# A change to a kernel

A Trainium2 kernel in raw Bass. Each change is traced through the code before it is run; then its result is given, and at the end why.

## The inputs

From the reference program:

~~~python
kernel_name = 'mk_seq_postln_d1_jaxref_r8_45ca34'
_drawn_inputs = setup_inputs
def setup_inputs(seed: int=0):
    np.random.seed(seed)
    _w = jnp.asarray
    def _L0_attn_setup():
        import jax, jax.numpy as jnp
        import numpy as np
        D_MODEL = 128
        NUM_HEADS = 16
        D_HEAD = D_MODEL // NUM_HEADS
        LAMBDA_INIT = 0.8
        EPS = 1e-05
        B, N = (4, 128)
        key = jax.random.key(seed)
        ks = jax.random.split(key, 10)
        w_scale = 1.0 / np.sqrt(D_MODEL)
        d2 = 2 * D_HEAD * NUM_HEADS
        return {'X': jax.random.normal(ks[0], (B, N, D_MODEL), jnp.float32), 'Wq': jax.random.normal(ks[1], (d2, D_MODEL), jnp.float32) * w_scale, 'Wk': jax.random.normal(ks[2], (d2, D_MODEL), jnp.float32) * w_scale, 'Wv': jax.random.normal(ks[3], (d2, D_MODEL), jnp.float32) * w_scale, 'Wo': jax.random.normal(ks[4], (D_MODEL, d2), jnp.float32) * w_scale, 'lq1': jax.random.normal(ks[5], (NUM_HEADS, D_HEAD), jnp.float32), 'lk1': jax.random.normal(ks[6], (NUM_HEADS, D_HEAD), jnp.float32), 'lq2': jax.random.normal(ks[7], (NUM_HEADS, D_HEAD), jnp.float32), 'lk2': jax.random.normal(ks[8], (NUM_HEADS, D_HEAD), jnp.float32), 'rms_scale': jnp.ones((2 * D_HEAD,), jnp.float32)}
    _L0_attn_in = _L0_attn_setup()
    def _L0_ffn_setup():
        import jax, jax.numpy as jnp
        import numpy as np
        key = jax.random.key(seed)
        k0, k1, k2, k3 = jax.random.split(key, 4)
        B, S, D, F, E = (8, 256, 128, 256, 8)
        x = jax.random.normal(k0, (B, S, D), dtype=jnp.float32)
        Wg = jax.random.normal(k1, (D, E), dtype=jnp.float32) * 0.02
        W1 = jax.random.normal(k2, (E, D, F), dtype=jnp.float32) * 0.02
        W2 = jax.random.normal(k3, (E, F, D), dtype=jnp.float32) * 0.02
        return {'x': x, 'Wg': Wg, 'W1': W1, 'W2': W2}
    _L0_ffn_in = _L0_ffn_setup()
    _d = {'L0_attn_X': _L0_attn_in['X'], 'L0_attn_Wq': _L0_attn_in['Wq'], 'L0_attn_Wk': _L0_attn_in['Wk'], 'L0_attn_Wv': _L0_attn_in['Wv'], 'L0_attn_Wo': _L0_attn_in['Wo'], 'L0_attn_lq1': _L0_attn_in['lq1'], 'L0_attn_lk1': _L0_attn_in['lk1'], 'L0_attn_lq2': _L0_attn_in['lq2'], 'L0_attn_lk2': _L0_attn_in['lk2'], 'L0_attn_rms_scale': _L0_attn_in['rms_scale'], 'L0_ffn_Wg': _L0_ffn_in['Wg'], 'L0_ffn_W1': _L0_ffn_in['W1'], 'L0_ffn_W2': _L0_ffn_in['W2']}
    _x0 = _d['L0_attn_X']
    _d['L0_attn_X'] = jax.random.normal(jax.random.fold_in(jax.random.key(seed), 1), (2, 1024, 128), dtype=_x0.dtype)
    del _x0
    return _d
def setup_inputs(seed=0):
    import zlib
    import numpy as np
    out = dict(_drawn_inputs(seed))
    spreads = {'L0_attn_rms_scale': (1.0, 0.2)}
    factors = {'L0_ffn_Wg': 8.0, 'L0_ffn_W1': 8.0, 'L0_ffn_W2': 8.0}
    for name, (base, spread) in spreads.items():
        noise = np.random.default_rng([zlib.crc32(name.encode()), seed]).standard_normal(out[name].shape)
        drawn = base * np.exp(spread * noise) if base else spread * noise
        out[name] = jnp.asarray(drawn.astype(out[name].dtype))
    for name, factor in factors.items():
        out[name] = (out[name] * factor).astype(out[name].dtype)
    return out
~~~

## The kernel

This version passes the check below. Parts that the changes do not touch are left out, as marked.

~~~python
from contextlib import ExitStack
import concourse.bass as bass
from concourse import mybir
ALU = mybir.AluOpType
ACT = mybir.ActivationFunctionType
AX = mybir.AxisListType
F32 = mybir.dt.float32
BF16 = mybir.dt.bfloat16
I32 = mybir.dt.int32
B, N, D = 2, 1024, 128
H, DH = 16, 8
E, F = 8, 256
T = B * N
CAP = T // E
LAMBDA_INIT, EPS = 0.8, 1e-5
SCALE = float(DH) ** -0.5
P = 128
BANK = 512
NT = N // P
TT = T // P
MAPS = 4
GB = 2 * H // MAPS
G = B * GB
ROWS = 9 * DH
SROWS = ROWS + 2
NBUF = 3
NRING = 4
NRING_B = 3
NSLOT = 6
COLS = 4
MAX_TILES = [7, 6, 4, 5, 0, 3, 1, 2]
FIRST_TILES = [3, 0, 1, 2, 7, 6, 4, 5]
SHIFT_LAG = 6
PIECE = 256
LEAD, LAG = 0.3, 0.26
FAR = 1 << 40
def spans(lo, hi):
    out = []
    while lo < hi:
        end = min(hi, (lo // BANK + 1) * BANK)
        out.append((lo, end))
        lo = end
    return out
LOAD_INC = 6 * 16
N_SMALL = P // (2 * DH) + 9
N_QK = B * 2 * 2 * 2
N_FIRST_QK = 4
N_EARLY_QK = 5
N_PROJ = N_QK + TT
PROJ_BANKS = 4
PROJ_FIRST = 9
PROJ_EVERY = 2
PROJ_ORDER = list(range(PROJ_FIRST)) + [i + d for i in range(PROJ_FIRST, N_QK) for d in (0, N_QK - PROJ_FIRST)] + list(range(2 * N_QK - PROJ_FIRST, N_PROJ))
STORED = [range(N_FIRST_QK), range(N_FIRST_QK, 6), range(6, 11), range(11, N_QK)]
SLOT_STORES = {1: 1, 2: 2, 4: 3}
WARM = 9
N_BITS = 30
SEARCH = N_BITS // 2
QUADS = TT // 4
HALF_Q = QUADS // B
N_HID = E * 2 * QUADS
Y_SOON = 3
Y_BLOCKS = [(4 * q, 4 * q + 4) for q in range(QUADS - 1)] + [(TT - 4, TT - 1), (TT - 1, TT)]
Y_UNITS = [(j, e) for j in range(len(Y_BLOCKS)) for e in range(E)]
Y_BANKS = [3, 4, 0, 5, 6, 7]
def max_units(tiles):
    out = []
    for i in tiles:
        for n, (a, z) in enumerate(spans(0, P * (i + 1))):
            maps = max(1, 1 << (BANK // (z - a)).bit_length() - 1)
            out += [(i, n, c, c + min(maps, MAPS), a, z) for c in range(0, MAPS, min(maps, MAPS))]
    return out
def holds_diagonal(unit):
    return unit[-1] > P * unit[0]
TILES = [(0, s) for s in range(NT // 2)] + [(1, s) for s in range(NT)]
NTILE = len(TILES)
def tile_span(j):
    half, s = TILES[j]
    return max(P * s, BANK * half), BANK * (half + 1)
def masked(j):
    return tile_span(j)[0] == P * TILES[j][1]
def tile_of(unit):
    return TILES.index((unit[3] // BANK, unit[0]))
def score_units(j):
    a, z = tile_span(j)
    maps = min(MAPS, max(1, 1 << (BANK // (z - a)).bit_length() - 1))
    return [(TILES[j][1], c, c + maps, a, z) for c in range(0, MAPS, maps)]
def pieces(j):
    a, z = tile_span(j)
    step_by = PIECE if TILES[j][1] else BANK
    return [(lo, min(lo + step_by, z)) for lo in range(a, z, step_by)]
def width(unit):
    return (unit[-1] - unit[-2]) * (unit[-3] - unit[-4])
MAX_ITEMS = [max_units(MAX_TILES if g else FIRST_TILES) for g in range(G)]
N_SCORE = [len(score_units(j)) for j in range(NTILE)]
# ... lines 96 to 132 left out
    def dense_step():
        nonlocal dve
        name, q = steps.pop(0)
        dve = max(dve, now + fill) + {"heads": 1300, "project": 2150, "x1": 650, "logits": 250}[name]
        dense_at[name, q] = dve + 100
        if (name, q) == ("project", HALF_Q - 1):
            dve += 2500
            for k in range(HALF_Q):
                dve += 1250
                dense_at["normal", k] = dve + 100
    def dense_ready():
        name, q = steps[0]
        if name == "heads":
            return dense_at.get(("heads", q - 1) if q else ("begin", 0), FAR)
        if name == "project":
            return max(dense_at["heads", q], dense_at["project", q - 1] if q else 0)
        return dense_at["normal" if name == "x1" else "x1", q]
# ... lines 150 to 164 left out
    def after_mask():
        nonlocal pool
        if stages and stages[0][0] <= pool:
            _, g, k = stages.pop(0)
            pool += (1060, 850, 735)[k]
            pool_order.append(("norm", g, k))
            if k < 2:
                stages.insert(0, (pool + 100, g, k + 1))
# ... lines 173 to 193 left out
    def flush_copies(start):
        nonlocal act
        while copies and copies[0][0] <= start:
            at, g, half = copies.pop(0)
            act = max(act, at) + 477
            act_order.append(("copy", g, half))
            copied[g, half] = act + 130
            if half:
                outs.extend([(act + 130 + wake, g, 0), (act + 130 + wake, g, 1)])
# ... lines 203 to 295 left out
PE_ORDER, DVE_ORDER, ACT_ORDER, POOL_ORDER = plan()
A_PLACE, A_LAST, B_THROUGH, B_OUT = {}, {}, {}, {}
# ... lines 298 to 320 left out
def build(nc, X, XT, WqT, WkT, WvT, WoT, lq1, lk1, lq2, lk2, rms, Wg, W1, W2, c_ident, c_causal, c_same, c_before,
          c_weight, c_step, out):
    parts_dram = nc.dram_tensor("parts", (2, 3, G * MAPS * DH, N), BF16).ap()
    first_dram = nc.dram_tensor("first", (3, 2, 2, MAPS * DH, BANK), BF16).ap()
    ctx = ExitStack()
    with ctx:
        def sb(name, shape, dt=F32):
            return ctx.enter_context(nc.sbuf_tensor(name, shape, dt))
        def sem(name):
            return ctx.enter_context(nc.semaphore(name))
        x_tok = sb("x_tok", [P, TT, D])
        xT = sb("xT", [P, T])
# ... lines 333 to 341 left out
        before = sb("before", [P, P])
# ... lines 343 to 354 left out
        def operand(whole, first, g, rows, c, a, z):
            if g:
                return whole[g % NBUF][0:rows, c, a:z]
            at = (a // BANK * MAPS + c) * BANK
            return first[0:rows, at + a % BANK:at + a % BANK + z - a]
        p_at = NBUF * nq
        probs = [arena[:, p_at + k * nq // 2:p_at + (k + 1) * nq // 2].rearrange("p (c n) -> p c n", c=MAPS) for k in range(NSLOT)]
        group_sb = a_b[:, 2 * nq:2 * nq + 3 * BANK].rearrange("p (r n) -> p r n", r=3)
# ... lines 363 to 366 left out
        rest = sb("rest", [P, 2, BANK])
# ... lines 368 to 415 left out
        width = GB * NT * 2 * 2 * DH
        sq_at, tok_at, oct_at = (2048, v_at), (NBUF * 2048 + 2048, v_at + width), (2 * 2048, late_at)
        o_tok = [arena[:, at:at + width].rearrange("p (t g h d) -> p t g h d", t=NT, g=GB, h=2) for at in tok_at]
        ocT = [arena[:, at:at + width].rearrange("p (q t a n) -> p q t a n", q=HALF_Q, t=4, a=2) for at in oct_at]
        y = o_all[:, 0:8, :, :, :].rearrange("p g t h d -> p (g t h d)").rearrange("p (t d) -> p t d", d=D)
        bank = [ctx.enter_context(nc.psum_tensor(f"bank{i}", [P, BANK], F32)) for i in range(8)]
        ring_a, ring_b, pv = bank[0:4], bank[4:7], bank[7]
        s_x = sem("s_x")
        s_wk = sem("s_wk")
        s_xrest = sem("s_xrest")
        s_warm = sem("s_warm")
        s_first = [sem(f"s_first{r}") for r in range(3)]
        s_half = [sem(f"s_half{h}") for h in range(2)]
        s_nlam = sem("s_nlam")
        s_x2 = sem("s_x2")
        s_masks = sem("s_masks")
        s_lam = sem("s_lam")
        s_w = sem("s_w")
        s_const = sem("s_const")
        s_pool_const = sem("s_pool_const")
        s_proj = sem("s_proj")
        s_gproj = sem("s_gproj")
        s_hi = sem("s_hi")
        s_rest = sem("s_rest")
        s_mid = sem("s_mid")
        s_lo = sem("s_lo")
        s_block = sem("s_block")
        s_brest = sem("s_brest")
# ... lines 444 to 482 left out
        s_selt = sem("s_selt")
        s_sel = sem("s_sel")
        s_gate = sem("s_gate")
        s_hid = sem("s_hid")
        s_gelu = sem("s_gelu")
        s_y = sem("s_y")
        s_yacc = sem("s_yacc")
        s_var = sem("s_var")
        s_std = sem("s_std")
        s_final = sem("s_final")
        s_out = sem("s_out")
        block = ctx.enter_context(nc.Block())
        def proj_bank(i):
            return bank[NRING + PROJ_ORDER.index(i) % PROJ_BANKS]
        def heads_bank(q):
            return 3 if q == 3 else 0
        def project_bank(q):
            return 0 if q == 3 else 2
        def x1_bank(q):
            return q % HALF_Q + q // HALF_Q
        def logits_bank(q):
            return 2 + q // HALF_Q
        def first_q_rows(h, r):
            rows, at, width, part = slice(3 * r * DH, 3 * (r + 1) * DH), h * MAPS * BANK, MAPS * BANK, 4 * MAPS * DH * BANK
            src = bass.AP(first_dram.tensor, r * part + h * DH * width, [[width, DH], [0, 3], [1, width]])
            return first_q[rows, at:at + width], src
        def first_k_rows(h, r):
            rows, at, width, part = slice(3 * r * DH, 3 * (r + 1) * DH), h * MAPS * BANK, MAPS * BANK, 4 * MAPS * DH * BANK
            src = bass.AP(first_dram.tensor, (2 + h) * DH * width, [[width, DH], [part, 3], [1, width]])
            return first_k[rows, at:at + width], src
        @block.sync
        def _(sp):
            sp.dma_start(xT[:, 0:BANK], XT[:, 0:BANK]).then_inc(s_x, 16)
            sp.dma_start(wq[:, :], WqT).then_inc(s_x, 16)
            sp.dma_start(xT[:, BANK:N], XT[:, BANK:N]).then_inc(s_xrest, 16)
            sp.wait_ge(s_x, 16 * 2)
            sp.dma_start(xT[:, N:T], XT[:, N:T]).then_inc(s_x2, 16)
            sp.dma_start(wv[:, :], WvT).then_inc(s_x2, 16)
            sp.dma_start(causal[:, BANK - P:BANK], c_causal).then_inc(s_masks, 16)
            sp.dma_start(ident[:, :], c_ident).then_inc(s_masks, 16)
            def store_first(r):
                sp.dma_start(first_dram[r].rearrange("q h f n -> (q h f) n"), group_sb[:, r, :]).then_inc(s_first[r], 16)
            def store(u):
                b, half, t0, qk = u // 8, u // 4 % 2, u // 2 % 2 * BANK, u % 2
                p0 = MAPS * DH if u < N_FIRST_QK else 0
                f0 = (2 * b + half) * P
                sp.dma_start(parts_dram[qk, :, f0 + p0:f0 + P, t0:t0 + BANK].rearrange("r p n -> p r n"),
                             part_sb[u][p0:P, :, :]).then_inc(s_stored[[u in x for x in STORED].index(True)], 16)
            def load(g):
                buf, row, group, part = g % NBUF, MAPS * N, MAPS * DH * N, G * MAPS * DH * N
                for r in range(3):
                    rows = slice(3 * r * DH, 3 * (r + 1) * DH)
                    q_src = bass.AP(parts_dram.tensor, g * group + r * part, [[row, DH], [0, 3], [1, row]])
                    k_src = bass.AP(parts_dram.tensor, g * group + 3 * part, [[row, DH], [part, 3], [1, row]])
                    sp.dma_start(q_op[buf][rows, :, :].rearrange("p c n -> p (c n)"), q_src).then_inc(s_load[buf], 16)
                    sp.dma_start(k_op[buf][rows, :, :].rearrange("p c n -> p (c n)"), k_src).then_inc(s_load[buf], 16)
            def shift(g):
                sp.wait_ge(s_afree, A_PLACE["shift", g] + 1)
                for r in range(2):
                    sp.dma_start(a_b[ROWS + r:ROWS + r + 1, g % NBUF * nq:(g % NBUF + 1) * nq].rearrange("a (x q) -> a x q", q=P),
                                 mT[r * MAPS * NT:(r + 1) * MAPS * NT, :]).then_inc(s_shift, 16)
            for r, done in enumerate((s_hi, s_mid, s_lo)):
                sp.wait_ge(done, 1)
                store_first(r)
            sp.wait_ge(s_pool_const, 1)
            for r in range(2):
                sp.wait_ge(s_first[r], 16)
                sp.dma_start(*first_q_rows(0, r)).then_inc(s_half[0], 16)
            sp.wait_ge(s_first[2], 16)
            for r in range(3):
                sp.dma_start(*first_k_rows(0, r)).then_inc(s_half[0], 16)
            sp.dma_start(*first_q_rows(0, 2)).then_inc(s_half[0], 16)
            for r in range(3):
                sp.dma_start(*first_q_rows(1, r)).then_inc(s_half[1], 16)
                sp.dma_start(*first_k_rows(1, r)).then_inc(s_half[1], 16)
            for m, v in enumerate((lq1, lk1, lq2, lk2)):
                sp.dma_start(lvec[:, m, :, :].rearrange("p h d -> p (h d)"),
                             v.rearrange("(a h) d -> a (h d)", a=1).partition_broadcast(P)).then_inc(s_lam, 16)
            for u in range(N_EARLY_QK):
                sp.wait_ge(s_lo, u + 2)
                store(u)
            sp.wait_ge(s_stored[0], 16 * len(STORED[0]))
            load(1)
            for u in range(N_EARLY_QK, N_QK):
                sp.wait_ge(s_blo, u - N_EARLY_QK + 1)
                store(u)
            shift(0)
            load(2)
            for k in range(1, len(STORED)):
                sp.wait_ge(s_stored[k], 16 * len(STORED[k]))
            small = [(rmscol[2 * DH * r:2 * DH * (r + 1), :], rms.rearrange("(n a) -> n a", a=1)) for r in range(P // (2 * DH))]
            small += [(same[:, :], c_same), (before[:, :], c_before),
# ... lines 575 to 583 left out
            for g in range(2, G):
# ... lines 585 to 587 left out
                shift(g)
            for j, (t0, t1) in enumerate(Y_BLOCKS):
                sp.wait_ge(s_final, j + 1)
                b, n0 = t0 // NT, t0 % NT * P
                sp.dma_start(out[b, n0:n0 + (t1 - t0) * P, :].rearrange("(t p) d -> p t d", p=P),
                             y[:, t0:t1, :]).then_inc(s_out, 16)
            sp.wait_ge(s_out, 16 * len(Y_BLOCKS))
        @block.gpsimd
        def _(pool):
            nc.gpsimd.memset(arena[64:P, NBUF * nq // 2:NBUF * nq].bitcast(I32), 0x3F803F80).then_inc(s_pool_const, 1)
            pool.wait_ge(s_pool_const, 1)
            nc.gpsimd.memset(v_grp[:, :, :, :, :], 0.0).then_inc(s_pool_const, 1)
            pool.wait_ge(s_pool_const, 2)
            nc.gpsimd.memset(v_grp[:, :, :, :, 2 * DH:2 * DH + 1], 1.0).then_inc(s_pool_const, 1)
            for e in range(E):
                nc.gpsimd.memset(order[:, e:e + 1], float(E - e)).then_inc(s_pool_const, 1)
            pool.wait_ge(s_pool_const, 3)
            def block_low(k):
                pool.wait_ge(s_bmid, k + 1)
                nc.gpsimd.tensor_tensor(out=part_sb[N_EARLY_QK + k][:, 2, :], in0=block_sb[:, k % 6, :],
                                        in1=part_sb[N_EARLY_QK + k][:, 1, :], op=ALU.subtract).then_inc(s_blo, 1)
            for k in range(N_QK - N_EARLY_QK):
                pool.wait_ge(s_block, k + 1)
                nc.gpsimd.tensor_tensor(out=block_sb[:, k % 6, :], in0=block_sb[:, k % 6, :],
                                        in1=part_sb[N_EARLY_QK + k][:, 0, :], op=ALU.subtract).then_inc(s_brest, 1)
                if k >= 1:
                    block_low(k - 1)
            block_low(N_QK - N_EARLY_QK - 1)
            pool.wait_ge(s_vcopy, TT)
            nc.gpsimd.tensor_copy(v_grp[:, 0, :, :, 0:2 * DH], v_all[:, 0, :, :, :]).then_inc(s_vgrp, 1)
            def waited(s, value):
                pool.wait_ge(s, value)
                pool.sem_inc(s_seen, 1)
            def over_sums(g):
                if g:
                    waited(s_ochain, 3 * g)
                waited(s_rinv, g + 1)
                nc.gpsimd.tensor_tensor(out=o_norm[:, :, :, :].rearrange("p t c d -> p (t c) d"),
                                        in0=o_tr[:, :, :, 0:2 * DH].rearrange("p t c d -> p (t c) d"),
                                        in1=rinv[:, :, :].rearrange("p t c -> p (t c)").unsqueeze(2).broadcast_to([P, NT * MAPS, 2 * DH]),
                                        op=ALU.mult).then_inc(s_ochain, 1)
            def weigh_second(g):
                waited(s_ochain, 3 * g + 1)
                if g == 0:
                    waited(s_nlam, 4)
                pool.sem_inc(s_ouse, 1)
                lam = nlam[:, g, :]
                for h in range(2):
                    last = nc.gpsimd.tensor_tensor(out=o_two[:, :, h, :], in0=o_norm[:, :, 2 * h + 1, :],
                                                   in1=lam[:, h:h + 1].unsqueeze(1).broadcast_to([P, NT, 2 * DH]), op=ALU.mult)
                last.then_inc(s_ochain, 1)
            def add_maps(g):
                waited(s_ochain, 3 * g + 2)
                nc.gpsimd.tensor_tensor(out=o_all[:, 1 + g, :, :, :], in0=o_norm[:, :, 0:MAPS:2, :],
                                        in1=o_two[:, :, :, :], op=ALU.add).then_inc(s_ochain, 1)
            for kind, g, what in POOL_ORDER:
                if kind == "mask":
                    slot = (g * NTILE + what) % NSLOT
                    waited(s_bfree, B_THROUGH[g, what])
                    nc.gpsimd.affine_select(out=probs[slot][:, :, 0:P], in_=probs[slot][:, :, 0:P], compare_op=ALU.is_ge,
                                            fill=0.0, base=0, pattern=[[0, MAPS], [1, P]],
                                            channel_multiplier=-1).then_inc(s_mask, 1)
                elif kind == "values":
                    nc.gpsimd.tensor_copy(v_grp[:, g % NBUF, :, :, 0:2 * DH].rearrange("p h t d -> p (h t) d"),
                                          v_all[:, g, :, :, :].rearrange("p h t d -> p (h t) d")).then_inc(s_vgrp, 1)
                else:
                    (over_sums, weigh_second, add_maps)[what](g)
        @block.scalar
        def _(act):
            nc.scalar.dma_start(wk[:, :], WkT).then_inc(s_wk, 16)
            def early(k):
                return (group_sb, bank[1]) if k == 0 else (part_sb[k - 1], proj_bank(k - 1))
            def mid(k):
                act.wait_ge(s_rest, k + 1)
                nc.scalar.activation(early(k)[0][:, 1, :], rest[:, k % 2, :], ACT.Copy).then_inc(s_mid, 1)
            for k in range(1 + N_EARLY_QK):
                if k:
                    act.wait_ge(s_proj, k)
                else:
                    act.wait_ge(s_gproj, 1)
                nc.scalar.activation(early(k)[0][:, 0, :], early(k)[1][:, :], ACT.Copy).then_inc(s_hi, 1)
                if k >= 1:
                    mid(k - 1)
            mid(N_EARLY_QK)
            def block_mid(k):
                act.wait_ge(s_brest, k + 1)
                nc.scalar.activation(part_sb[N_EARLY_QK + k][:, 1, :], block_sb[:, k % 6, :], ACT.Copy).then_inc(s_bmid, 1)
            def copy_values(t):
                act.wait_ge(s_vproj, t + 1)
                b, i = t // NT, t % NT
                nc.scalar.activation(v_all[:, b * GB:(b + 1) * GB, :, i, :],
                                     proj_bank(N_QK + t)[:, 0:2 * DH * H].rearrange("p (g h d) -> p g h d", g=GB, h=2),
                                     ACT.Copy).then_inc(s_vcopy, 1)
            for u in range(N_EARLY_QK, N_QK):
                k = u - N_EARLY_QK
                act.wait_ge(s_proj, u + 1)
                if k >= 6:
                    act.wait_ge(s_blo, k - 5)
                nc.scalar.activation(block_sb[:, k % 6, :], proj_bank(u)[:, :], ACT.Copy)
                nc.scalar.activation(part_sb[u][:, 0, :], proj_bank(u)[:, :], ACT.Copy).then_inc(s_block, 1)
                if u >= PROJ_FIRST:
                    copy_values(u - PROJ_FIRST)
                if k >= 1:
                    block_mid(k - 1)
            block_mid(N_QK - N_EARLY_QK - 1)
            for t in range(N_QK - PROJ_FIRST, TT):
                copy_values(t)
            act.wait_ge(s_stored[0], 16 * len(STORED[0]))
            def copy_out(g, half):
                act.wait_ge(s_pfree, NSLOT + g * NTILE + (NTILE if half else NT // 2))
                nc.scalar.activation(oT[:, half * BANK:(half + 1) * BANK], pv[:, :], ACT.Copy).then_inc(s_ocopy, 1)
            def out_transposed(g, half, idx):
                if half == 0 and g:
                    act.wait_ge(s_ouse, g)
                act.wait_ge(s_bfill, idx + 1)
                nc.scalar.activation(o_tr[:, 4 * half:4 * half + 4, :, :].rearrange("p t c d -> p (t c d)"), ring_b[idx % NRING_B][:, :],
                                     ACT.Copy).then_inc(s_bfree, 1)
            def score(g, unit, idx):
                s, c0, c1, a, z = unit
# ... lines 707 to 729 left out
            def exponentials(b):
                act.wait_ge(s_lgsub, b + 1)
                nc.scalar.activation(key[:, b * NT:(b + 1) * NT, :], pr[:, b * NT:(b + 1) * NT, :], ACT.Exp).then_inc(s_lgexp, 1)
            exponentials(0)
            for kind, i in late_order():
# ... lines 735 to 743 left out
                elif kind == "heads":
                    act.wait_ge(s_oct, i + 1)
                    nc.scalar.activation(ocT[1][:, i % HALF_Q, 0:2, :, :].rearrange("p t a n -> p (t a n)"), bank[heads_bank(i)][:, :], ACT.Copy)
                    nc.scalar.activation(ocT[1][:, i % HALF_Q, 2:4, :, :].rearrange("p t a n -> p (t a n)"), bank[heads_bank(i) + 1][:, :],
                                         ACT.Copy).then_inc(s_octc, 1)
                elif kind == "x1":
                    act.wait_ge(s_x1t, i + 1)
                    nc.scalar.activation(xT[:, i * BANK:(i + 1) * BANK], bank[x1_bank(i)][:, :], ACT.Copy).then_inc(s_x1tc, 1)
                elif kind == "exp":
                    exponentials(i)
            for j, (t0, t1) in enumerate(Y_BLOCKS):
                act.wait_ge(s_var, j + 1)
                nc.scalar.activation(rstd[:, t0:t1], rstd[:, t0:t1], ACT.Sqrt).then_inc(s_std, 1)
        @block.vector
        def _(dve):
            nc.vector.memset(ones[:, :], 1.0).then_inc(s_warm, 1)
            nc.vector.memset(causal[:, 0:BANK - P], 0.0).then_inc(s_const, 1)
            nc.vector.memset(m_parts[:, :, :], 0.0)
            nc.vector.memset(m_raw[:, :, :, :, :], -3.0e38).then_inc(s_const, 1)
            def early(k):
                return (group_sb, bank[1]) if k == 0 else (part_sb[k - 1], proj_bank(k - 1))
            def low(k):
                dve.wait_ge(s_mid, k + 1)
                nc.vector.tensor_tensor(out=early(k)[0][:, 2, :], in0=rest[:, k % 2, :], in1=early(k)[0][:, 1, :],
                                        op=ALU.subtract).then_inc(s_lo, 1)
            for k in range(1 + N_EARLY_QK):
                dve.wait_ge(s_hi, k + 1)
                if k >= 2:
                    dve.wait_ge(s_lo, k - 1)
                nc.vector.tensor_tensor(out=rest[:, k % 2, :], in0=early(k)[1][:, :], in1=early(k)[0][:, 0, :],
                                        op=ALU.subtract).then_inc(s_rest, 1)
                if k >= 1:
                    low(k - 1)
            low(N_EARLY_QK)
            dve.wait_ge(s_masks, 16 * 2)
            nc.vector.tensor_copy(identb[:, :], ident[:, :]).then_inc(s_const, 1)
            def weigh_vectors():
                dve.wait_ge(s_lam, 16 * 4)
                nc.vector.tensor_tensor(out=lprod[:, :, :, :], in0=lvec[:, 0:4:2, :, :], in1=lvec[:, 1:4:2, :, :], op=ALU.mult).then_inc(s_nlam, 1)
                dve.wait_ge(s_nlam, 1)
                nc.vector.tensor_reduce(out=lsum[:, :, :], in_=lprod[:, :, :, :], axis=AX.X, op=ALU.add).then_inc(s_nlam, 1)
            def weigh_maps():
                dve.wait_ge(s_lexp, 1)
                for b in range(B):
                    nc.vector.scalar_tensor_tensor(out=nlam[:, b * GB:(b + 1) * GB, :].rearrange("p g h -> p (g h)"),
                                                   in0=lexp[:, 1, :], scalar=-LAMBDA_INIT, in1=lexp[:, 0, :],
                                                   op0=ALU.add, op1=ALU.subtract).then_inc(s_nlam, 1)
            dve.wait_ge(s_const, 3)
            def take_max(g, unit, slot):
# ... lines 793 to 795 left out
                if holds_diagonal(unit):
                    for c in range(c0, c1):
                        here = slice((c - c0) * w, (c - c0 + 1) * w)
                        last = nc.vector.tensor_tensor_reduce(out=summed[:, slot, here], in0=src[:, here],
                                                              in1=causal[:, BANK - w:BANK], scale=1.0, scalar=-3.0e38,
                                                              op0=ALU.add, op1=ALU.max, accum_out=to[:, c:c + 1])
                    return last
                return nc.vector.tensor_reduce(out=to[:, c0:c1], in_=src[:, 0:(c1 - c0) * w].rearrange("p (c k) -> p c k", k=w),
                                               axis=AX.X, op=ALU.max)
            def split_max(g, k):
                if k == 0:
                    dve.wait_ge(s_afree, A_LAST[g] + 1)
                    dve.wait_ge(s_mchain, 3 * g)
                    nc.vector.tensor_reduce(out=m_neg[:, :], in_=m_raw[:, g % 2, :, :, :].rearrange("p c t n -> p (c t) n"),
                                            axis=AX.X, op=ALU.max, negate=True).then_inc(s_mchain, 1)
                elif k == 1:
                    dve.wait_ge(s_mchain, 3 * g + 1)
                    nc.vector.tensor_copy(m_parts[:, 0, :], m_neg[:, :]).then_inc(s_mchain, 1)
                else:
                    dve.wait_ge(s_mchain, 3 * g + 2)
                    nc.vector.tensor_tensor(out=m_parts[:, 1, :], in0=m_neg[:, :], in1=m_parts[:, 0, :],
                                            op=ALU.subtract).then_inc(s_mchain, 1)
            def copy_shift(g, idx):
                if g:
                    dve.wait_ge(s_shift, 32 * g)
                nc.vector.tensor_copy(mT[:, :], ring_a[idx % NRING][0:2 * MAPS * NT, 0:P]).then_inc(s_afree, 1)
            def invert_sums(g):
                dve.wait_ge(s_bfree, B_OUT[g])
                nc.vector.reciprocal(rinv[:, :, :], o_tr[:, :, :, 2 * DH]).then_inc(s_rinv, 1)
            idx = 0
            for kind, g, what in DVE_ORDER:
# ... lines 827 to 844 left out
            def link(ins):
                chain[0] += 1
                ins.then_inc(s_dchain, 1)
                dve.wait_ge(s_dchain, chain[0])
            V = nc.vector
            def invert_root(x, n):
                g, s = guess[:, 0:n], step[:, 0:n]
                link(V.tensor_scalar(g.bitcast(I32), x.bitcast(I32), 1, None, ALU.logical_shift_right))
                link(V.tensor_scalar(g.bitcast(I32), g.bitcast(I32), -1.0, float(0x5F3759DF), ALU.mult, ALU.add))
                for k in range(3):
                    link(V.scalar_tensor_tensor(out=s, in0=g, scalar=-0.5, in1=g, op0=ALU.mult, op1=ALU.mult))
                    link(V.tensor_tensor(out=s, in0=s, in1=x, op=ALU.mult))
                    link(V.scalar_tensor_tensor(out=x if k == 2 else g, in0=s, scalar=1.5, in1=g, op0=ALU.add, op1=ALU.mult))
            def squares(g0, g1):
                b = g0 // GB
                n = (g1 - g0) * NT * 2
                at = sq_at[b] + (g0 - b * GB) * NT * 2 * 2 * DH
                sq = arena[:, at:at + n * 2 * DH].rearrange("p (n d) -> p n d", d=2 * DH)
                flat = o_all[:, 1 + g0:1 + g1, :, :, :].rearrange("p g t h d -> p (g t h) d")
                link(V.tensor_tensor(out=sq, in0=flat, in1=flat, op=ALU.mult))
                link(V.tensor_reduce(out=ss[:, g0 * NT * 2:g1 * NT * 2], in_=sq, axis=AX.X, op=ALU.add))
            def normalise_heads(b):
                n = GB * NT * 2
                ssb = ss[:, b * n:(b + 1) * n]
                link(V.tensor_scalar(ssb, ssb, 1.0 / (2 * DH), EPS, ALU.mult, ALU.add))
                invert_root(ssb, n)
                inv = ssb.rearrange("p (g t h) -> p g t h", g=GB, t=NT)
                for h in range(2):
                    last = V.tensor_tensor(out=o_tok[b][:, :, :, h, :].rearrange("p t g d -> p g t d"),
                                           in0=o_all[:, 1 + b * GB:1 + (b + 1) * GB, :, h, :],
                                           in1=inv[:, :, :, h].unsqueeze(3).broadcast_to([P, GB, NT, 2 * DH]), op=ALU.mult)
                last.then_inc(s_onorm, 1)
            def quad_stats(x, t0, t1):
                for t in range(t0, t1):
                    last = V.bn_stats(stats[:, t, :], x[:, t, :])
                link(last)
                for t in range(t0, t1):
                    last = V.bn_aggr(mv[:, t, :], stats[:, t, :])
                link(last)
                return V.tensor_scalar(rstd[:, t0:t1], mv[:, t0:t1, 1], EPS, None, ALU.add)
            def quad_normalised(x, t0, t1):
                for t in range(t0, t1):
                    last = V.tensor_scalar(x[:, t, :], x[:, t, :], mv[:, t, 0:1], rstd[:, t:t + 1], ALU.subtract, ALU.mult)
                return last
            def residual(q):
                dve.wait_ge(s_proj_o, q + 1)
                xq = x_tok[:, 4 * q:4 * q + 4, :].rearrange("p t d -> p (t d)")
                V.tensor_tensor(out=xq, in0=bank[project_bank(q)][:, :], in1=xq, op=ALU.add).then_inc(s_x1sum, 1)
                dve.wait_ge(s_x1sum, q + 1)
                link(quad_stats(x_tok, 4 * q, 4 * q + 4))
            def first_layernorm(b):
                invert_root(rstd[:, b * NT:(b + 1) * NT], NT)
                for q in range(b * HALF_Q, (b + 1) * HALF_Q):
                    quad_normalised(x_tok, 4 * q, 4 * q + 4).then_inc(s_x1, 1)
            def router_logits(b):
                tiles = slice(b * NT, (b + 1) * NT)
                dve.wait_ge(s_logit, (b + 1) * HALF_Q)
                at = b * NT * E
                link(V.tensor_copy(lg[:, tiles, :], bank[logits_bank(b * HALF_Q)][:, at:at + NT * E].rearrange("p (t e) -> p t e", e=E)))
                link(V.tensor_reduce(out=rt1[:, tiles], in_=lg[:, tiles, :], axis=AX.X, op=ALU.max))
                V.tensor_tensor(out=pr[:, tiles, :], in0=lg[:, tiles, :], in1=rt1[:, tiles].unsqueeze(2).broadcast_to([P, NT, E]),
                                op=ALU.subtract).then_inc(s_lgsub, 1)
            dve.wait_ge(s_w, 16 * N_SMALL)
            link(V.tensor_scalar(wo[:, :, :], wo[:, :, :], rmscol[:, 0:1], 1.0 - LAMBDA_INIT, ALU.mult, ALU.mult))
# ... lines 909 to 921 left out
            for q in range(HALF_Q):
                dve.wait_ge(s_x1t, q + 1)
                V.tensor_copy(xT[:, q * BANK:(q + 1) * BANK], bank[x1_bank(q)][:, :]).then_inc(s_x1tc, 1)
            router_logits(0)
            V.tensor_copy(sameb[:, :], same[:, :])
# ... lines 927 to 938 left out
            def wide(x):
                return x.unsqueeze(2).broadcast_to([P, TT, E])
# ... lines 941 to 986 left out
            dve.wait_ge(s_gate, 1)
            for j, (t0, t1) in enumerate(Y_BLOCKS):
                for e in range(E):
                    i = Y_UNITS.index((j, e))
# ... lines 991 to 997 left out
                    last.then_inc(s_yacc, 1)
                dve.wait_ge(s_yacc, (j + 1) * E)
                quad_stats(y, t0, t1).then_inc(s_var, 1)
                dve.wait_ge(s_std, j + 1)
                link(V.reciprocal(rstd[:, t0:t1], rstd[:, t0:t1]))
                quad_normalised(y, t0, t1).then_inc(s_final, 1)
        @block.tensor
        def _(pe):
            def projection(i):
                place = PROJ_ORDER.index(i)
                dst, last = proj_bank(i), PROJ_ORDER[place - PROJ_BANKS] if place >= PROJ_BANKS else -1
                if 0 <= last < N_EARLY_QK:
                    pe.wait_ge(s_rest, last + 2)
                elif N_EARLY_QK <= last < N_QK:
                    pe.wait_ge(s_block, last - N_EARLY_QK + 1)
                elif last >= N_QK:
                    pe.wait_ge(s_vcopy, last - N_QK + 1)
                if i < N_QK:
                    b, half, w, t0 = i // 8, i // 4 % 2, (wq, wk)[i % 2], i // 2 % 2 * BANK
                    nc.tensor.matmul(dst[:, :], w[:, half * P:(half + 1) * P],
                                     xT[:, b * N + t0:b * N + t0 + BANK], start=True, stop=True).then_inc(s_proj, 1)
                else:
                    t = i - N_QK
                    nc.tensor.matmul(dst[:, 0:2 * DH * H], xT[:, t * P:(t + 1) * P], wv[:, :],
                                     start=True, stop=True).then_inc(s_vproj, 1)
            pe.wait_ge(s_warm, 1)
            for i in range(WARM):
                nc.tensor.matmul(bank[0][:, 0:P], ones[:, :], ones[:, :], start=True, stop=True)
            def keep_busy(cols, dst=bank[0]):
                nc.tensor.matmul(dst[:, 0:cols], wq[:, 0:P], xT[:, 0:cols], start=True, stop=True)
            def keep_shape():
                for j in range(COLS):
                    nc.tensor.matmul(pv[32 * j:32 * (j + 1), :], identb[:, 32 * j:32 * (j + 1)],
                                     identb[:, :].unsqueeze(1).broadcast_to([P, BANK // P, P]), start=True, stop=True)
            pe.wait_ge(s_x, 16 * 2)
            for j, w in enumerate((wq, wk)):
                if w is wk:
                    pe.wait_ge(s_wk, 16)
                for h in range(2):
                    if (w, h) == (wq, 1):
                        pe.wait_ge(s_xrest, 16)
                    last = nc.tensor.matmul(bank[1][64 * j + 32 * h:64 * j + 32 * (h + 1), :], w[:, 0:MAPS * DH],
                                            xT[:, h * BANK:(h + 1) * BANK], start=True, stop=True)
            last.then_inc(s_gproj, 1)
            for i in range(PROJ_BANKS):
                projection(i)
            for i in range(PROJ_BANKS, PROJ_FIRST - 1):
                keep_busy(PIECE)
                projection(i)
            pe.wait_ge(s_x2, 16 * 2)
            keep_busy(PIECE)
            projection(PROJ_FIRST - 1)
            keep_busy(BANK)
            def max_unit(g, unit, idx):
                i, n, c0, c1, a, z = unit
                if idx >= NRING:
                    pe.wait_ge(s_afree, idx - NRING + 1)
                for c in range(c0, c1):
                    at = (c - c0) * (z - a)
                    for j in range(COLS):
                        last = nc.tensor.matmul(ring_a[idx % NRING][32 * j:32 * (j + 1), at:at + z - a],
                                                operand(q_op, first_q, g, ROWS, c, i * P + 32 * j, i * P + 32 * (j + 1)),
                                                operand(k_op, first_k, g, ROWS, c, a, z), start=True, stop=True)
                last.then_inc(s_afill, 1)
            def shift_unit(g, idx):
                pe.wait_ge(s_mchain, 3 * (g + 1))
                pe.wait_ge(s_afree, idx - NRING + 1)
                for r in range(2):
                    last = nc.tensor.matmul(ring_a[idx % NRING][MAPS * NT * r:MAPS * NT * (r + 1), 0:P], m_parts[:, r, :], identb[:, :],
                                            start=True, stop=True)
                last.then_inc(s_afill, 1)
            def score_unit(g, unit, idx):
                s, c0, c1, a, z = unit
                if idx >= NRING_B:
                    pe.wait_ge(s_bfree, idx - NRING_B + 1)
                for c in range(c0, c1):
                    at = (c - c0) * (z - a)
                    for j in range(COLS):
                        last = nc.tensor.matmul(ring_b[idx % NRING_B][32 * j:32 * (j + 1), at:at + z - a],
                                                operand(k_op, first_k, g, SROWS, c, s * P + 32 * j, s * P + 32 * (j + 1)),
                                                operand(q_op, first_q, g, SROWS, c, a, z), start=True, stop=True)
                last.then_inc(s_bfill, 1)
            def out_unit(g, half, idx):
                pe.wait_ge(s_ocopy, 2 * g + half + 1)
                pe.wait_ge(s_bfree, idx - NRING_B + 1)
                for t in range(4):
                    last = nc.tensor.transpose(ring_b[idx % NRING_B][:, t * P:(t + 1) * P],
                                               oT[:, half * BANK + t * P:half * BANK + (t + 1) * P], ident[:, :])
                last.then_inc(s_bfill, 1)
            def products(g, j, span):
# ... lines 1088 to 1097 left out
                for c in range(MAPS):
                    last = nc.tensor.matmul(pv[32 * c:32 * c + 32, a - half * BANK:z - half * BANK],
                                            v_grp[:, g % NBUF, c // 2, s, :],
                                            probs[tile % NSLOT][:, c, a - base:z - base],
# ... lines 1102 to 1104 left out
            def heads(q):
                pe.wait_ge(s_onorm, q // HALF_Q + 1)
                if 1 <= q < HALF_Q:
                    pe.wait_ge(s_octc, q)
                for t in range(4):
                    for a in range(2):
                        last = nc.tensor.transpose(bank[heads_bank(q) + t // 2][:, (t % 2 * 2 + a) * P:(t % 2 * 2 + a + 1) * P],
                                                   o_tok[q // HALF_Q][:, 4 * (q % HALF_Q) + t, 4 * a:4 * a + 4, :, :].rearrange("p g h d -> p (g h d)"),
                                                   ident[:, :])
                last.then_inc(s_oct, 1)
            def project(q):
                pe.wait_ge(s_octc, q + 1)
                if q:
                    pe.wait_ge(s_x1sum, q)
                for t in range(4):
                    for a in range(2):
                        last = nc.tensor.matmul(bank[project_bank(q)][:, t * D:(t + 1) * D], ocT[q // HALF_Q][:, q % HALF_Q, t, a, :],
                                                wo[:, a, :], start=a == 0, stop=a == 1)
                last.then_inc(s_proj_o, 1)
            def x1_transposed(q):
                pe.wait_ge(s_x1, q + 1)
                for t in range(4):
                    last = nc.tensor.transpose(bank[x1_bank(q)][:, t * P:(t + 1) * P], x_tok[:, 4 * q + t, :], ident[:, :])
                last.then_inc(s_x1t, 1)
            def logits(q):
                pe.wait_ge(s_x1tc, q + 1)
                for t in range(4 * q, 4 * q + 4):
                    last = nc.tensor.matmul(bank[logits_bank(q)][:, t * E:(t + 1) * E], xT[:, t * P:(t + 1) * P], wg[:, :],
                                            start=True, stop=True)
                last.then_inc(s_logit, 1)
            pe.wait_ge(s_const, 3)
            pe.wait_ge(s_half[0], LOAD_INC)
            pe.sem_inc(s_pfree, NSLOT)
            to_logits = {"heads": heads, "project": project, "x1": x1_transposed, "logits": logits}
            a_idx = b_idx = 0
            to_project = PROJ_ORDER[PROJ_FIRST:]
            for kind, g, what in PE_ORDER:
                if kind == "max":
                    if g and what == MAX_ITEMS[g][0]:
                        pe.wait_ge(s_load[g % NBUF], (g // NBUF + (g % NBUF > 0)) * LOAD_INC)
                    elif not g and what[0] == NT - 1 and what[2] == what[4] == 0:
                        pe.wait_ge(s_half[1], LOAD_INC)
                    max_unit(g, what, a_idx)
                    a_idx += 1
# ... lines 1149 to 1171 left out
            def hidden(i):
                b, e, f, q = i // (2 * HALF_Q * E), i // (2 * HALF_Q) % E, i // HALF_Q % 2, i % HALF_Q
                if i >= 3:
                    pe.wait_ge(s_gelu, i - 2)
                n0 = (b * HALF_Q + q) * BANK
                nc.tensor.matmul(bank[5 + i % 3][:, :], w1[:, e, f * P:(f + 1) * P], xT[:, n0:n0 + BANK],
                                 start=True, stop=True).then_inc(s_hid, 1)
            def expert_out(i):
                j, e = Y_UNITS[i]
# ... lines 1181 to 1194 left out
            for kind, i in late_order():
# ... lines 1196 to 1199 left out
                elif kind == "probs":
                    pe.wait_ge(s_prob, 1)
                    nc.tensor.transpose(bank[0][:, 0:P], pr[:, :, :].rearrange("p t e -> p (t e)"), ident[:, :]).then_inc(s_prt, 1)
                elif kind == "search":
                    pe.wait_ge(s_count, i + 1)
                    nc.tensor.matmul(bank[1][:, 0:3], sameb[:, :], cnt[:, 0:3], start=True, stop=True).then_inc(s_total, 1)
                elif kind == "ties":
                    pe.wait_ge(s_tie, 1)
                    nc.tensor.matmul(bank[1][:, 8:9], sameb[:, :], cnt[:, 0:1], start=True, stop=True)
                    nc.tensor.matmul(bank[1][:, 16:17], beforeb[:, :], cnt[:, 1:2], start=True, stop=True).then_inc(s_tiesum, 1)
                elif kind == "y":
                    expert_out(i)
                elif kind == "picked":
                    pe.wait_ge(s_selt, 1)
                    nc.tensor.transpose(bank[2][:, 0:P], selT[:, :], ident[:, :]).then_inc(s_sel, 1)
            for i in range(Y_SOON, len(Y_UNITS)):
                expert_out(i)
_INS = ["X", "XT", "WqT", "WkT", "WvT", "WoT", "lq1", "lk1", "lq2", "lk2", "rms", "Wg", "W1", "W2",
        "c_ident", "c_causal", "c_same", "c_before", "c_weight", "c_step"]
def kernel(**inputs):
# ... lines 1220 to 1245 left out
    args = [nc.dram_tensor(n, a.shape, mybir.dt.from_np(a.dtype), kind="ExternalInput").ap() for n, a in ins.items()]
    args.append(nc.dram_tensor("out", (B, N, D), F32, kind="ExternalOutput").ap())
# ... lines 1248 to 1250 left out
~~~

## The check

Each version is built for the chip and then run in the instruction-level simulator with its race detector on. The run must end, and the outputs must be finite and agree with the reference within bounds. A version can fail by a data race, a semaphore race, a deadlock, NaN or inf, wrong values, a read of memory that it has not written, or a refusal by the build. The simulator fills memory that was never written with NaN and refuses most reads of bytes that still belong to an earlier tile.

## Change 1, to the kernel above

~~~diff
--- before.py
+++ after.py
@@ -54,6 +54,7 @@
 STORED = [range(N_FIRST_QK), range(N_FIRST_QK, 6), range(6, 11), range(11, N_QK)]
 SLOT_STORES = {1: 1, 2: 2, 4: 3}
 WARM = 9
+HALVES = (slice(0, PIECE), slice(PIECE, BANK))
 N_BITS = 30
 SEARCH = N_BITS // 2
 QUADS = TT // 4
@@ -542,15 +543,13 @@
                     sp.dma_start(a_b[ROWS + r:ROWS + r + 1, g % NBUF * nq:(g % NBUF + 1) * nq].rearrange("a (x q) -> a x q", q=P),
                                  mT[r * MAPS * NT:(r + 1) * MAPS * NT, :]).then_inc(s_shift, 16)
             for r, done in enumerate((s_hi, s_mid, s_lo)):
-                sp.wait_ge(done, 1)
+                sp.wait_ge(done, 2)
                 store_first(r)
             sp.wait_ge(s_pool_const, 1)
             for r in range(2):
                 sp.wait_ge(s_first[r], 16)
                 sp.dma_start(*first_q_rows(0, r)).then_inc(s_half[0], 16)
             sp.wait_ge(s_first[2], 16)
-            for r in range(3):
-                sp.dma_start(*first_k_rows(0, r)).then_inc(s_half[0], 16)
             sp.dma_start(*first_q_rows(0, 2)).then_inc(s_half[0], 16)
             for r in range(3):
                 sp.dma_start(*first_q_rows(1, r)).then_inc(s_half[1], 16)
@@ -559,7 +558,7 @@
                 sp.dma_start(lvec[:, m, :, :].rearrange("p h d -> p (h d)"),
                              v.rearrange("(a h) d -> a (h d)", a=1).partition_broadcast(P)).then_inc(s_lam, 16)
             for u in range(N_EARLY_QK):
-                sp.wait_ge(s_lo, u + 2)
+                sp.wait_ge(s_lo, u + 3)
                 store(u)
             sp.wait_ge(s_stored[0], 16 * len(STORED[0]))
             load(1)
@@ -602,6 +601,10 @@
             for e in range(E):
                 nc.gpsimd.memset(order[:, e:e + 1], float(E - e)).then_inc(s_pool_const, 1)
             pool.wait_ge(s_pool_const, 3)
+            for r in range(3):
+                pool.wait_ge(s_first[r], 16)
+            for r in range(3):
+                nc.gpsimd.dma_start(*first_k_rows(0, r)).then_inc(s_half[0], 16)
             def block_low(k):
                 pool.wait_ge(s_bmid, k + 1)
                 nc.gpsimd.tensor_tensor(out=part_sb[N_EARLY_QK + k][:, 2, :], in0=block_sb[:, k % 6, :],
@@ -658,15 +661,18 @@
             def early(k):
                 return (group_sb, bank[1]) if k == 0 else (part_sb[k - 1], proj_bank(k - 1))
             def mid(k):
+                act.wait_ge(s_rest, k + 2)
+                nc.scalar.activation(early(k)[0][:, 1, :], rest[:, k % 2, :], ACT.Copy).then_inc(s_mid, 1)
+            act.wait_ge(s_gproj, 1)
+            for c in HALVES:
+                nc.scalar.activation(group_sb[:, 0, c], bank[1][:, c], ACT.Copy).then_inc(s_hi, 1)
+            for k, c in enumerate(HALVES):
                 act.wait_ge(s_rest, k + 1)
-                nc.scalar.activation(early(k)[0][:, 1, :], rest[:, k % 2, :], ACT.Copy).then_inc(s_mid, 1)
-            for k in range(1 + N_EARLY_QK):
-                if k:
-                    act.wait_ge(s_proj, k)
-                else:
-                    act.wait_ge(s_gproj, 1)
+                nc.scalar.activation(group_sb[:, 1, c], rest[:, 0, c], ACT.Copy).then_inc(s_mid, 1)
+            for k in range(1, 1 + N_EARLY_QK):
+                act.wait_ge(s_proj, k)
                 nc.scalar.activation(early(k)[0][:, 0, :], early(k)[1][:, :], ACT.Copy).then_inc(s_hi, 1)
-                if k >= 1:
+                if k >= 2:
                     mid(k - 1)
             mid(N_EARLY_QK)
             def block_mid(k):
@@ -763,16 +769,22 @@
             def early(k):
                 return (group_sb, bank[1]) if k == 0 else (part_sb[k - 1], proj_bank(k - 1))
             def low(k):
-                dve.wait_ge(s_mid, k + 1)
+                dve.wait_ge(s_mid, k + 2)
                 nc.vector.tensor_tensor(out=early(k)[0][:, 2, :], in0=rest[:, k % 2, :], in1=early(k)[0][:, 1, :],
                                         op=ALU.subtract).then_inc(s_lo, 1)
-            for k in range(1 + N_EARLY_QK):
+            for k, c in enumerate(HALVES):
                 dve.wait_ge(s_hi, k + 1)
+                nc.vector.tensor_tensor(out=rest[:, 0, c], in0=bank[1][:, c], in1=group_sb[:, 0, c], op=ALU.subtract).then_inc(s_rest, 1)
+            for k, c in enumerate(HALVES):
+                dve.wait_ge(s_mid, k + 1)
+                nc.vector.tensor_tensor(out=group_sb[:, 2, c], in0=rest[:, 0, c], in1=group_sb[:, 1, c], op=ALU.subtract).then_inc(s_lo, 1)
+            for k in range(1, 1 + N_EARLY_QK):
+                dve.wait_ge(s_hi, k + 2)
                 if k >= 2:
-                    dve.wait_ge(s_lo, k - 1)
+                    dve.wait_ge(s_lo, k)
                 nc.vector.tensor_tensor(out=rest[:, k % 2, :], in0=early(k)[1][:, :], in1=early(k)[0][:, 0, :],
                                         op=ALU.subtract).then_inc(s_rest, 1)
-                if k >= 1:
+                if k >= 2:
                     low(k - 1)
             low(N_EARLY_QK)
             dve.wait_ge(s_masks, 16 * 2)
@@ -1007,7 +1019,7 @@
                 place = PROJ_ORDER.index(i)
                 dst, last = proj_bank(i), PROJ_ORDER[place - PROJ_BANKS] if place >= PROJ_BANKS else -1
                 if 0 <= last < N_EARLY_QK:
-                    pe.wait_ge(s_rest, last + 2)
+                    pe.wait_ge(s_rest, last + 3)
                 elif N_EARLY_QK <= last < N_QK:
                     pe.wait_ge(s_block, last - N_EARLY_QK + 1)
                 elif last >= N_QK:
~~~

### Trace

1. Hunks, in order.
 - New constant `HALVES`: columns 0:256 and 256:512.
 - SP stores of `group_sb` wait for 2 on `s_hi`, `s_mid`, `s_lo`.
 - SP drops three `first_k_rows(0, r)` loads on `s_half[0]`.
 - SP's early stores wait for `s_lo` at u + 3.
 - Pool gains three waits on `s_first` and three DMAs into `first_k`, adding to `s_half[0]`.
 - Scalar handles k = 0 by halves: `bank[1]` to `group_sb[:, 0, c]`, then `rest[:, 0, c]` to `group_sb[:, 1, c]`; `mid(k)` waits for k + 2.
 - Vector handles k = 0 by halves: it reads `bank[1][:, c]`, writes `rest[:, 0, c]` and `group_sb[:, 2, c]`; later waits shift by one.
 - PE's early bank reuse waits for `s_rest` at last + 3.

2. Do the SP thresholds cover all of `group_sb`? `s_hi` gets one increment per half, so 2 means both parts 0; Scalar is strict FIFO by the Trainium skill's PSUM page. `s_mid` at 2 covers both parts 1, `s_lo` at 2 both parts 2. No increment for k = 1 can stand in for a half's: each comes later on the same in-order engine. Each store reads whole rows of a finished part.

3. `s_half[0]` arithmetic. SP now adds 16 for q rows 0, 1 and 2, which is 48; Pool adds 3 × 16 = 48. The printed wait is `pe.wait_ge(s_half[0], LOAD_INC)` with 96. Only all six full completions reach 96, so partial engine counts from the two queues cannot release it early.

4. Pool's loads. Each k source spans all three parts through `[part, 3]`, so it needs all three stores. `for r in range(3): pool.wait_ge(s_first[r], 16)` comes before the first DMA. The transfer is a same-dtype copy between DRAM and SBUF, legal on the Pool queue. The definition of `first_k` is left out; the row slices 0:24, 24:48 and 48:72 are disjoint and unchanged. The Pool memset on `arena[64:P, ...]` completed before `pool.wait_ge(s_pool_const, 1)` let Pool proceed, so it precedes these DMAs whether or not they overlap.

5. Can Pool's new wait close a cycle? The stores need SP, which needs counts of 2 from Scalar and Vector. Those need `s_gproj` and each other, nothing from Pool. The `s_pool_const >= 1` that SP wants comes from Pool's first memset, ahead of the new wait. Scalar's later `s_blo` wait needs Pool only after Pool has passed. No cycle.

6. Early counters by hand. `s_rest`: halves give 1 and 2, then k = 1 gives 3 and k = 5 gives 7. `mid(1)` waits for 3, `mid(5)` for 7. `s_mid` and `s_lo` follow the same shape; `low(5)` waits `s_mid` at 7. `s_hi` reaches 3 at k = 1, matching `dve.wait_ge(s_hi, k + 2)`, and 7 at k = 5.
 `store(0)` waits `s_lo` at 3, which is `low(1)` filling `part_sb[0]`; `store(4)` waits 7, the last increment. PE with last = 0 waits `s_rest` at 3, which is Vector's k = 1 read of `proj_bank(0)`; last = 4 waits 7. All agree.

7. Is a `rest` slot overwritten early? k = 1 writes slot 1, its first use. k = 2 writes slot 0 after `s_lo >= 2`, both half lows. k = 3 writes slot 1 after 3, which is `low(1)`. k = 5 waits for 5, `low(3)`. Each low had waited for the matching `mid`, so Scalar's read is over too. Vector's same-engine read of `rest[:, 0, c]` in the half lows is ordered through `s_mid`, since Scalar first waited on `s_rest`.

8. Progress of the halves. Scalar: hi 0, hi 1, mid 0 (rest 1), mid 1 (rest 2), then `s_proj`. Vector: rest 0 (hi 1), rest 1 (hi 2), low 0 (mid 1), low 1 (mid 2), then `s_hi >= 3`. Every wait names an earlier step of the other engine. No deadlock.

9. Question: do the two engines share `bank[1]` at one time? Scalar issues, with no wait between, `ACT.Copy` from `bank[1][:, 0:256]` and from `bank[1][:, 256:512]`. Vector starts on `dve.wait_ge(s_hi, 1)`, met when the first copy completes, and reads `bank[1][:, 0:256]`. Scalar's second copy is then due or running, over all 128 partitions. Nothing orders Vector's first subtract against Scalar's second copy: the `s_hi >= 2` wait guards only Vector's second subtract, and Scalar waits on `s_rest` only after both copies.
 The columns differ, but `bank[1]` is one [128, 512] fp32 tensor, 2 KiB per partition, hence one bank. The Trainium skill's PSUM page says Scalar and Vector on the same bank and quadrant at the same time raise a collision, two reads and disjoint columns included, and that colliding readers mostly get wrong data.

10. Did the old code have this? It copied all of `bank[1]` on Scalar, and Vector waited for that one increment; Scalar then moved on to `proj_bank(0)`, which is `bank[4]`. Later early steps still take a whole bank on Scalar before Vector reads it. The half split alone creates the overlap.

11. Length of the overlap. By the skill's Vector page, a 256-column Scalar PSUM read costs about 172 + 256 cycles at 1.2 GHz, about 357 ns. Vector's 256-column read is of like length and begins near the start of Scalar's second copy. Overlap is the normal schedule, not a rare one.

12. Weighing. The semaphore renumbering, the moved DMAs, the slot reuse and the queue order close. What stays open is the unordered pair of reads of `bank[1]` by Scalar and Vector, met at the start of the kernel. The bytes do not overlap and both are reads, so a detector that compares only bytes would let it by; one that follows the bank rule stops there. The forecast is a PSUM bank conflict on `bank[1]`, with a pass as the main alternative.

Verdict before the run: it fails with a data race (chance of passing: 38 in 100).

### Result

The version failed with a data race.

~~~text
PsumBankConflict: PSUM bank conflict (core 0): DVE READ(bank1) and the earlier Activation READ(bank1) both use PSUM bank 1, partitions 0-31, and nothing orders them: the earlier instruction is Activation instruction #3 and engine DVE is only synchronized with Activation instructions through #2.
Prior Instruction I-978 : ACT Activation out=[dt.bfloat16@arena_set+8448:[[65536, 128], [1, 256]]] in=[dt.float32@bank1_set+256:[[512, 128], [1, 256]], 0, 1, 0] func=ActivationFunctionType.Copy  update:S[s_hi]++1
Current Instruction I-2819 : DVE TensorTensor wait:S[s_hi]>=1 out=[dt.float32@rest_set:[[1024, 128], [1, 256]]] in=[dt.float32@bank1_set:[[512, 128], [1, 256]], dt.bfloat16@arena_set+8192:[[65536, 128], [1, 256]]] op=AluOpType.subtract  update:S[s_rest]++1
Prior Instruction Traceback:
  File 
~~~

## Trying a fix

Step 9 found this. In the message, ACT's read at offset 256 (Activation #3) is the second half copy; DVE's subtract waits `S[s_hi]>=1`, so it knows Activation only through #2. Both halves use bank 1; the first subtract must wait for both copies.

~~~diff
--- before.py
+++ after.py
@@ -773,6 +773,6 @@
                 nc.vector.tensor_tensor(out=early(k)[0][:, 2, :], in0=rest[:, k % 2, :], in1=early(k)[0][:, 1, :],
                                         op=ALU.subtract).then_inc(s_lo, 1)
-            for k, c in enumerate(HALVES):
-                dve.wait_ge(s_hi, k + 1)
+            dve.wait_ge(s_hi, len(HALVES))
+            for c in HALVES:
                 nc.vector.tensor_tensor(out=rest[:, 0, c], in0=bank[1][:, c], in1=group_sb[:, 0, c], op=ALU.subtract).then_inc(s_rest, 1)
             for k, c in enumerate(HALVES):
~~~

A count of 2 orders both Scalar copies before either Vector read of `bank[1]`; Scalar then reads only `rest` and later banks. No increment changes, and both copies come before Scalar's first wait on `s_rest`, so no cycle arises. The rest and low halves still advance by half. PE's later writes to `bank[1]` follow through `s_lo`, `s_first[2]` and `s_half[0]`. The remaining risk is a fault this one hid, such as the k loads moved to Pool; a pass is likely. Chance of passing: 88 in 100.

The patched version stopped with an error in the simulator.

~~~text
RuntimeError: Attempt to update semaphore #107 s_half0 in software dma but it must start at 0 and instead its value is 32
~~~

### A second try, on top of the first

The first try's cause stands: the bank message is gone, and a fault that it hid now shows. The value 32 of `s_half0` is two completed SP loads, `first_q_rows(0, r)` for r = 0 and 1, each adding 16 after `s_first[0]` and `s_first[1]`. Pool starts `first_k_rows(0, r)` only after `s_first[2]` and adds to the same semaphore. A software DMA's semaphore must be 0 at its first use, as the Trainium skill's DMA page also says. Step 3 checked only the sum of 96. The change's `nc.gpsimd.dma_start(...).then_inc(s_half[0], 16)` set it off. The Pool loads need a semaphore of their own, and PE must wait for 48 on each, since each queue issues three loads. This keeps the loads on Pool. `s_half[1]` is raised in the printed code by SP alone.

~~~diff
--- before.py
+++ after.py
@@ -428,4 +428,5 @@
         s_first = [sem(f"s_first{r}") for r in range(3)]
         s_half = [sem(f"s_half{h}") for h in range(2)]
+        s_khalf = sem("s_khalf")
         s_nlam = sem("s_nlam")
         s_x2 = sem("s_x2")
@@ -605,5 +606,5 @@
                 pool.wait_ge(s_first[r], 16)
             for r in range(3):
-                nc.gpsimd.dma_start(*first_k_rows(0, r)).then_inc(s_half[0], 16)
+                nc.gpsimd.dma_start(*first_k_rows(0, r)).then_inc(s_khalf, 16)
             def block_low(k):
                 pool.wait_ge(s_bmid, k + 1)
@@ -1146,5 +1147,6 @@
                 last.then_inc(s_logit, 1)
             pe.wait_ge(s_const, 3)
-            pe.wait_ge(s_half[0], LOAD_INC)
+            pe.wait_ge(s_half[0], LOAD_INC // 2)
+            pe.wait_ge(s_khalf, LOAD_INC // 2)
             pe.sem_inc(s_pfree, NSLOT)
             to_logits = {"heads": heads, "project": project, "x1": x1_transposed, "logits": logits}
~~~

`s_khalf` is 0 when Pool first uses it and ends at 48; `s_half[0]` also ends at 48 with three SP loads. PE waits for both totals before its first score matmul, so all six loads have landed and no partial count suffices. The new risks are a left-out wait on `s_half[0]` for 96, which would deadlock, one more semaphore, and some later fault still hidden. None is visible in the printed lines, so a pass is likely. Chance of passing: 87 in 100.

The patched version passed the check.

The pass confirms both mends together; the patched version was not run on a chip. The patch cures both faults, giving up the overlap of Scalar's second copy with Vector's first subtract; the later half steps and Pool's loads stay. "checked only the sum of 96" is false: step 3 also weighed partial counts. No left-out 96 wait stopped this run.

## Why change 1 failed

Two rules decide the case. The first, in the Trainium skill's PSUM page: two engines may not use one bank and quadrant unordered, reads and disjoint columns included. Before the change, one Scalar copy of the whole bank preceded Vector's read. Where the two reads overlap on a chip, the results would be at risk: the page measured overlapping Scalar and Vector reads raising `PSUM_COLLISION`, and says that colliding readers mostly get wrong data.

The second, in the skill's DMA page and enforced by the simulator: a software DMA's semaphore is dedicated and must be 0 at its first use. Before the change, SP alone raised `s_half[0]` in the printed code. Full completion counts do not meet this rule: the right total can still come from a semaphore that another queue had raised before the first Pool DMA.

The trace in hindsight. The forecast was right. Step 9 decided it, down to the exact pair of instructions, and step 10 correctly found that the old whole-bank copy had protected Vector's read. The result settles the doubt in step 12: between two engines in PSUM the detector follows bank and quadrant, not bytes.

Step 12 was wrong that the moved DMAs close. The sum in step 3 was right, but it did not ask whether a Pool DMA may add to a semaphore that SP had already raised; the first try's run stopped there. The patched version passed with `s_khalf` apart, which bears out the rest of the moved loads as patched. Step 4 rested partly on the left-out definition of `first_k`.

To carry over. When a PSUM evacuation is cut into column pieces so that a second engine can start on the first piece, check whether the first engine still touches the same bank and quadrant afterwards with nothing that orders this against the second engine's access; disjoint columns and two reads do not make that safe. When a DMA moves to the Pool queue, check also that its semaphore is still 0 at its first use there; a right total is not enough.
